# A change to a kernel

A Trainium2 kernel in raw Bass. Each change is traced through the code before it is run; then its result is given, and at the end why.

## The inputs

From the reference program:

~~~python
kernel_name = 'mk_seq_postln_d1_jaxref_r8_8e675a'
~~~

The reference program's inputs, by name, type and shape:

~~~text
L0_attn_x: float32 [4, 512, 256]
L0_attn_Wq: float32 [256, 256]
L0_attn_bq: float32 [256]
L0_attn_Wk: float32 [256, 256]
L0_attn_bk: float32 [256]
L0_attn_Wv: float32 [256, 256]
L0_attn_bv: float32 [256]
L0_attn_Wo: float32 [256, 256]
L0_attn_bo: float32 [256]
L0_ffn_w_gate: float32 [256, 8]
L0_ffn_w_gate_up: float32 [8, 256, 256]
L0_ffn_w_down: float32 [8, 128, 256]
L0_ffn_w_sh_gate_up: float32 [256, 1024]
L0_ffn_w_sh_down: float32 [512, 256]
~~~

## The kernel

This version passes the check below. Parts that the changes do not touch are left out, as marked.

~~~python
from contextlib import ExitStack
import numpy as np
import concourse.bass as bass
from concourse import mybir
F32 = mybir.dt.float32
F32R = mybir.dt.float32r
BF16 = mybir.dt.bfloat16
I32 = mybir.dt.int32
U32 = mybir.dt.uint32
ALU = mybir.AluOpType
ACT = mybir.ActivationFunctionType
AX = mybir.AxisListType
P = 128
NB, SEQ, D = 4, 512, 256
KD = D // P
NH, DH = 16, 16
HB = P // DH
NE, TOPK, IM, IS = 8, 2, 128, 512
CS = IS // P
TB = SEQ // P
T = NB * TB
TOK = NB * SEQ
NT = -(-((TOK * TOPK + NE * (P - 1)) // P) // 4) * 4
# ... lines 24 to 26 left out
AW = KD * 2 * D + KD * D + KD * D
WKV, WQ, WO = 0, KD * 2 * D, KD * 2 * D + KD * D
SH_GU = 0
SH_DN = SH_GU + KD * 2 * IS
EX = SH_DN + CS * D
EX_W = KD * 2 * IM + D
FW = EX + NE * EX_W
CHUNK = 512
NCH = FW // CHUNK
TAG = 2
HEAT = 12
DT = D + TAG
UNIT = 2
EARLY_B = 2
AHEAD = 2
RING = 4
# ... lines 43 to 46 left out
C_ID, C_BLK = 0, P
# ... lines 48 to 56 left out
def build(nc, xT, x, watt, batt, bq, wffn, wgate, consts, out):
# ... lines 58 to 60 left out
    with ctx:
# ... lines 62 to 69 left out
        one_f = sb("one_f", [P, P], F32R)
        b_row = sb("b_row", [P, 3 * D], F32R)
        bq_sb = sb("bq_sb", [P, KD])
        wg_sb = sb("wg_sb", [P, KD, NE])
        wa_hi = sb("wa_hi", [P, AW], F32R)
        wa_lo = sb("wa_lo", [P, AW], F32R)
# ... lines 76 to 81 left out
        x1 = sb("x1", [P, T, DT])
# ... lines 83 to 89 left out
        ot_hi = sb("ot_hi", [P, KD, SEQ], F32R)
        ot_lo = sb("ot_lo", [P, KD, SEQ], F32R)
# ... lines 92 to 120 left out
        dst = sb("dst", [P, NT], U32)
# ... lines 122 to 125 left out
        diag = stage[:, :, :].rearrange("p a (t n) -> p (a t) n", n=P).rearrange("p (t j) n -> p t j n", j=TOPK)
        sg, hf = xt_raw[:, 0], xt_raw[:, 1]
        hh_hi = xt_hi[:, :, :, :].rearrange("p a k n -> p (a k) n")
        hh_lo = xt_lo[:, :, :, :].rearrange("p a k n -> p (a k) n")
        def hh(b):
            if b % 2 == 0:
                return hh_hi, hh_lo
# ... lines 133 to 140 stand in the diff
            return o.rearrange("p (n i j d) -> p n i j d", n=1, i=UNIT, j=TOPK, d=D)
        free = [homes(k_sb[:, :, :].rearrange("p t d -> p (t d)")),
                homes(v_sb[:, :, :, :].rearrange("p t k n -> p (t k n)")[:, 0:TB * D]),
# ... lines 144 to 147 left out
        pair = [free[n % n_pair][:, 0] for n in range(T // UNIT)]
        ident = cst[:, C_ID:C_ID + P]
        blk = cst[:, C_BLK:C_BLK + P]
# ... lines 151 to 158 stand in the diff
        names = """
            heat_ready b_cleared ones_ready bf_ready bias_in bias_ready cst_in small_in
            watt_in0 watt_in0b watt_in1 watt_in2 kvw_split qw_split ow_split
            xt_half_in xt_in0 xt_in1 xhi_half_out xlo_half_out xhi_ready xlo_first xlo_ready
            res_in0 res_in1 res_in2 res_in3 stage_in0 stage_in1 wf_split fill_made spare_in
            kv_mm kv_out q_mm q_out kvp_mm kvm_out num_mm o_out ot_mm ot_hi_out ot_lo_out
            y_mm r_out st_out mom_out nw_out nw_last_out x1_out
# ... lines 166 to 168 left out
            sgu_mm sg_out sh_out shh_out shl_out sdn_mm sres_out
            dst_out xt_e_mm xe_hi_out xe_lo_out egu_mm eg_out eh_out
            eht_mm he_hi_out he_lo_out ey_mm ey_out
            diag_out acc_out bn_out ln_out ln_last_out fin_out fin_last_out stored
            dve_chain pool_chain""".split()
        S = {n: sem(n) for n in names}
        xg_in = [sem(f"xg_in{u}") for u in range(RING)]
        ey_st = [sem(f"ey_st{u}") for u in range(RING)]
        pair_in = [sem(f"pair_in{n}") for n in range(T // UNIT)]
        xt_in = [S["xt_in0"], S["xt_in1"]]
        stage_in = [S["stage_in0"], S["stage_in1"]]
        def rstd(g, link, h):
            va, y, m = nw[:, h, 0, :], nw[:, h, 1, :], nw[:, h, 3, :]
            link(g.tensor_scalar(va, mv[:, h, :, 1], EPS_LN, None, ALU.add),
# ... lines 183 to 187 left out
        def _(sp):
# ... lines 189 to 197 left out
            sp.dma_start(wa_raw[:, WQ:WO], watt[:, WQ:WO]).then_inc(S["watt_in1"], 16)
# ... lines 199 to 201 left out
            sp.dma_start(wa_raw[:, WO:AW], watt[:, WO:AW]).then_inc(S["watt_in2"], 16)
# ... lines 203 to 228 left out
            for e in range(NE):
                pad = sp.value_load(pad_row[0:1, e:e + 1], min_val=0, max_val=SPARE - P)
                sp.dma_start(x_scat[bass.ds(pad, P), :], fill[:, :]).then_inc(S["pads_in"], 16)
# ... lines 232 to 236 left out
            def load_tile(j, u):
                if j >= RING:
                    sp.wait_ge(S["xe_lo_out"], j - RING + 1)
                row = sp.value_load(row_i[0:1, RING - 1 + j:RING + j], min_val=0, max_val=SPARE)
                sp.dma_start(xg[:, u, :], x_scat[bass.ds(row, P), :]).then_inc(xg_in[u], 16)
            for j in range(NT):
                load_tile(j, j % RING)
            for u in range(RING):
                sp.wait_ge(ey_st[u], 16 * (NT // RING))
            for n in range(T // UNIT):
                if n >= n_pair:
                    sp.wait_ge(S["acc_out"], UNIT * (n - n_pair + 1))
# ... lines 249 to 251 left out
            for n in range(T // UNIT):
                done = (n + 1) * UNIT - (T - TB)
                if done <= 0:
                    sp.wait_ge(S["fin_out"], (n + 1) * UNIT)
                else:
                    sp.wait_ge(S["fin_last_out"], done)
                b, t = divmod(n * UNIT, TB)
                sp.dma_start(out[b].rearrange("(t p) d -> p t d", p=P)[:, t:t + UNIT, :],
                             x1[:, n * UNIT:(n + 1) * UNIT, 0:D]).then_inc(S["stored"], 16)
            sp.wait_ge(S["stored"], 16 * (T // UNIT))
        @block.tensor
        def _(pe):
            mm = nc.tensor.matmul
            def split3(o, w_hi, w_lo, m_hi, m_lo, start, stop, **more):
                mm(o, w_hi, m_hi, start=start, stop=False, **more)
                mm(o, w_hi, m_lo, start=False, stop=False, **more)
                return mm(o, w_lo, m_hi, start=False, stop=stop, **more)
            def proj_kv(b, t):
# ... lines 270 to 281 left out
                mm(o, one_f[:, :], b_row[:, 0:2 * D], start=False, stop=True).then_inc(S["kv_mm"], 1)
            def proj_q(b, ms=range(KD)):
                if b == 0:
                    pe.wait_ge(S["qw_split"], 2)
                for m in ms:
# ... lines 287 to 291 left out
                    for k in range(KD):
                        w = slice(WQ + k * D + m * P, WQ + k * D + (m + 1) * P)
                        last = split3(o, wa_hi[:, w], wa_lo[:, w], xt_hi[:, b % 2, k, :], xt_lo[:, b % 2, k, :],
                                      k == 0, k == KD - 1)
                    last.then_inc(S["q_mm"], 1)
            def k_t_v(b):
                pe.wait_ge(S["kv_out"], TB * (b + 1))
                if b >= 1:
                    pe.wait_ge(S["ot_hi_out"], KD * (b - 1) + 1)
                    pe.wait_ge(S["ot_lo_out"], KD * (b - 1) + 1)
                for m in range(KD):
                    o = bank[4][:, m * (P + 1):(m + 1) * (P + 1)]
                    for t in range(TB):
                        last = mm(o, k_sb[:, t, m * P:(m + 1) * P], v_sb[:, t, m, :],
                                  start=(t == 0), stop=(t == TB - 1))
                last.then_inc(S["kvp_mm"], 1)
            def attend(b, ts):
                pe.wait_ge(S["kvm_out"], b + 1)
                pe.wait_ge(S["q_out"], KD * (b + 1))
                for t in ts:
                    if t >= 2:
                        pe.wait_ge(S["o_out"], TB * b + t - 1)
                    elif b >= 1:
                        pe.wait_ge(S["r_out"], TB * b)
                    o = bank[5 + t % 2]
                    for m in range(KD):
                        last = mm(o[:, m * (P + HB):(m + 1) * (P + HB)], q_t[:, m, t * P:(t + 1) * P], kvm[:, m, :],
                                  start=True, stop=True)
                    last.then_inc(S["num_mm"], 1)
            def o_transposed(b):
                if b >= 1:
                    pe.wait_ge(S["ot_lo_out"], KD * b)
# ... lines 324 to 350 stand in the diff
                    pe.wait_ge(S["q_out"], KD * (b + 3))
                for t in range(TB):
                    for m in range(KD):
                        last = nc.tensor.transpose(x1t_bank(b, m)[:, t * P:(t + 1) * P],
                                                   x1[:, b * TB + t, m * P:(m + 1) * P], ident)
                last.then_inc(S["x1t_mm"], 1)
            def router(b):
                pe.wait_ge(S["x1f_out"], KD * (b + 1))
                pe.wait_ge(S["ot_lo_out"], KD * min(b + 2, NB))
                if b >= 1:
                    pe.wait_ge(S["lg_out"], b)
                for t in range(TB):
                    for k in range(KD):
                        last = mm(lg_bank[:, t * NE:(t + 1) * NE], x1_t[:, k, t * P:(t + 1) * P], wg_sb[:, k, :],
                                  start=(k == 0), stop=(k == KD - 1))
# ... lines 366 to 371 stand in the diff
                o = bank[4 if b < 2 else 5][:, 0:(TB + 1) * NE]
                h = hot_m[:, b * TB * NE:(b + 1) * TB * NE]
                mm(o[:, 0:TB * NE], tri[:, :], h, start=True, stop=False, skip_group_check=True)
                for s in range(1, TB + 1):
                    last = mm(o[:, s * NE:], ones[:, :], h[:, 0:(TB + 1 - s) * NE], start=False, stop=(s == TB),
                              skip_group_check=True)
                last.then_inc(S["rank_mm"], 1)
            def shared_gu(b, c, part=None):
                i = b * CS + c
# ... lines 381 to 383 left out
                if i >= 2:
                    pe.wait_ge(S["sh_out"], i - 1)
                for g in range(2) if part is None else (part,):
                    o = bank[2 * (i % 2) + g][:, :]
                    for k in range(KD):
                        w = slice(SH_GU + k * 2 * IS + g * IS + c * P, SH_GU + k * 2 * IS + g * IS + (c + 1) * P)
                        last = split3(o, wf_hi[:, w], wf_lo[:, w], x1t_hi[:, b, k, :], x1t_lo[:, b, k, :],
# ... lines 391 to 418 stand in the diff
                       wa_raw[:, WKV + k * 2 * D:WKV + (k + 1) * 2 * D], start=(k == 0), stop=False)
                def bias(t):
                    mm(first_bank[t][:, :], one_f[:, :], b_row[:, 0:2 * D], start=False, stop=True
                       ).then_inc(S["kv_mm"], 1)
                pe.wait_ge(S["xt_half_in"], 16)
                for k in range(KD):
                    pe.wait_ge(S["watt_in0" if k == 0 else "watt_in0b"], 16)
                    for t in range(TB // 2):
                        product(t, k)
                pe.wait_ge(xt_in[0], 16)
                for k in range(KD):
                    product(TB // 2, k)
                pe.wait_ge(S["ones_ready"], 2)
                pe.wait_ge(S["bias_ready"], 1)
                for t in range(TB // 2 + 1):
                    bias(t)
                for k in range(KD):
                    product(TB - 1, k)
                bias(TB - 1)
            pe.wait_ge(S["heat_ready"], 1)
            for _ in range(HEAT):
                mm(bank[7][:, :], heat[:, 0:P], heat[:, :], start=True, stop=True)
            first_kv()
            pe.wait_ge(S["xhi_ready"], 1)
# ... lines 443 to 449 stand in the diff
                more = b + 1 < NB
                k_t_v(b)
                if more:
# ... lines 453 to 499 left out
            shared_gu(2, 0)
            shared_dn(1, 0)
            shared_dn(1, 1)
# ... lines 503 to 509 stand in the diff
            def experts_of(q):
                word = pe.value_load(te_i[0:1, bass.ds(q, 1)], min_val=0, max_val=(1 << (E_BITS * WORD_TILES)) - 1)
                return [(word >> (E_BITS * n)) & (NE - 1) for n in range(WORD_TILES)]
            ex_hi, ex_lo = (o[:, EX:].rearrange("p (e n) -> p e n", e=NE) for o in (wf_hi, wf_lo))
            def e_gate_up(j, u, e):
                pe.wait_ge(S["xe_lo_out"], j + 1)
# ... lines 516 to 530 stand in the diff
            pe.wait_ge(S["wf_split"], 2 * NCH)
            expert0, expert1, expert2 = experts_of(0)[RING - 1:]
# ... lines 533 to 552 stand in the diff
            experts = experts_of(WORDS - 1)
            for s in range(NT - 2, NT + 1):
                if s + 1 < NT:
                    e_gate_up(s + 1, (s + 1) % RING, experts[s - NT + RING])
                if s < NT:
                    e_h_transposed(s, s % RING)
                e_down(s - 1, (s - 1) % RING, experts[s - NT + 2])
            pe.wait_ge(S["he_lo_out"], NT)
            for c in range(AHEAD, CS):
                shared_gu(2, c)
            for c in range(CS - 1):
                shared_gu(3, c)
            pe.wait_ge(S["ey_out"], NT)
            pe.wait_ge(S["diag_out"], TB * TOPK)
# ... lines 567 to 572 stand in the diff
        def _(act):
            copy, activation = nc.scalar.copy, nc.scalar.activation
            HS = SEQ // 2
# ... lines 576 to 584 left out
            def split_x_hi(b):
# ... lines 586 to 588 left out
                for k in range(KD):
                    last = copy(xt_hi[:, b % 2, k, :], xt_raw[:, b % 2, k, :])
                last.then_inc(S["xhi_ready"], 1)
            def kv_out(b, t):
# ... lines 593 to 595 left out
                o = first_bank[t] if b == 0 else bank[t % 2]
                activation(k_sb[:, t, :], o[:, 0:D], ACT.Relu, scale=cst[:, C_DEC + t:C_DEC + t + 1])
                copy(v_sb[:, t, :, 0:P], o[:, D:2 * D].rearrange("p (k n) -> p k n", k=KD)).then_inc(S["kv_out"], 1)
            def q_out(b, ms=range(KD)):
                for m in ms:
                    act.wait_ge(S["q_mm"], KD * b + m + 1)
                    if b >= 1:
# ... lines 603 to 612 stand in the diff
                    act.wait_ge(S["nw_last_out"], 1)
                else:
                    act.wait_ge(S["nw_out"], b + 1)
                for t in range(TB):
                    r = x1[:, b * TB + t, 0:D]
                    activation(r, r, ACT.Identity, scale=nw[:, b, 1, t:t + 1], bias=nw[:, b, 3, t:t + 1]
                               ).then_inc(S["x1_out"], 1)
            def x1f_out(b):
# ... lines 621 to 624 left out
                for m in range(KD):
                    copy(x1_t[:, m, :], x1t_bank(b, m)[:, :]).then_inc(S["x1f_out"], 1)
                act.wait_ge(S["x1f_out"], KD * (b + 1))
                for m in range(KD):
                    copy(x1t_hi[:, b, m, :], x1_t[:, m, :]).then_inc(S["x1hi_out"], 1)
            def shared_sg(b, c):
                i = b * CS + c
                act.wait_ge(S["sgu_mm"], i + 1)
                if i >= 2:
                    act.wait_ge(S["sh_out"], i - 1)
                activation(sg[:, i % 2, :], bank[2 * (i % 2)][:, :], ACT.Silu).then_inc(S["sg_out"], 1)
            def shared_hh(b, c):
                i = b * CS + c
                act.wait_ge(S["sh_out"], i + 1)
                if c == 0 and b == 1:
                    act.wait_ge(S["y_mm"], T)
                if c == 0 and b >= 2:
                    act.wait_ge(S["sdn_mm"], 2 * (b - 1))
                copy(hh(b)[0][:, c, :], hf[:, i % 2, :]).then_inc(S["shh_out"], 1)
            for h, (loaded, done) in enumerate(((S["xt_half_in"], S["xhi_half_out"]), (xt_in[0], S["xhi_ready"]))):
                n = slice(h * SEQ // 2, (h + 1) * SEQ // 2)
                act.wait_ge(loaded, 16)
                copy(xt_hi[:, 0, :, n], xt_raw[:, 0, :, n]).then_inc(done, 1)
# ... lines 648 to 655 left out
            for b in range(NB - 1):
# ... lines 657 to 666 left out
                else:
                    q_out(b + 1)
                    ot_hi_out(b)
# ... lines 670 to 676 left out
            ot_hi_out(NB - 1)
# ... lines 678 to 688 left out
            for c in range(1, CS):
# ... lines 690 to 693 left out
            activation(warm[:, 1:2], warm[:, 0:1], ACT.Silu)
            for c in range(AHEAD):
                shared_sg(2, c)
# ... lines 697 to 744 stand in the diff
                    e_h_hi(s, s % RING)
                e_y(s - 1, (s - 1) % RING, (s - 1) // RING)
            def apply_norm(b, t):
                act.wait_ge(S["ln_out"], b + 1)
                r = x1[:, b * TB + t, 0:D]
                activation(r, r, ACT.Identity, scale=nw[:, b, 1, t:t + 1], bias=nw[:, b, 3, t:t + 1]
                           ).then_inc(S["fin_out"], 1)
            for b, c in [(2, c) for c in range(AHEAD, CS)] + [(3, c) for c in range(CS)]:
                shared_sg(b, c)
                shared_hh(b, c)
            for b in range(NB - 1):
                for t in range(TB):
                    apply_norm(b, t)
        @block.vector
        def _(dve):
# ... lines 760 to 766 left out
            def split_w(at, n):
                raw = wa_raw[:, at:at + n]
                link(v.tensor_copy(wa_hi[:, at:at + n], raw))
                return v.tensor_tensor(wa_lo[:, at:at + n], raw, wa_hi[:, at:at + n].bitcast(F32), ALU.subtract)
# ... lines 771 to 776 left out
            v.memset(one_f[32:33, :].bitcast(F32), 1.0).then_inc(S["ones_ready"], 1)
            v.memset(ones[:, :], 1.0).then_inc(S["ones_ready"], 1)
            def split_first_x_lo(h, made, done):
                dve.wait_ge(made, 1)
                n = slice(h * SEQ // 2, (h + 1) * SEQ // 2)
                v.tensor_tensor(xt_lo[:, 0, :, n], xt_raw[:, 0, :, n], xt_hi[:, 0, :, n].bitcast(F32), ALU.subtract
                                ).then_inc(done, 1)
# ... lines 784 to 797 left out
            for k in range(KD):
                split_w(WO + k * D, D).then_inc(S["ow_split"], 1)
            dve.wait_ge(S["cst_in"], 16)
            v.tensor_copy(tri[:, :], cst[:, C_TRI:C_TRI + P]).then_inc(S["bf_ready"], 1)
            v.memset(cnt[:, 1, :], 1.0)
            link(v.tensor_scalar(base[:, 0, :], cst[:, C_IOTA:C_IOTA + NE], float(REG), None, ALU.mult))
            def kvm_out(b):
# ... lines 805 to 807 left out
                o = bank[4][:, 0:KD * (P + 1)].rearrange("p (m n) -> p m n", m=KD)
# ... lines 809 to 811 left out
            def o_out(b, t):
                dve.wait_ge(S["num_mm"], TB * b + t + 1)
                o = bank[5 + t % 2][:, 0:KD * (P + HB)].rearrange("p (k n) -> p k n", k=KD)
                zt = z[:, t % 2]
# ... lines 816 to 822 stand in the diff
            def ot_lo_out(b):
                if b >= 1:
                    dve.wait_ge(S["y_mm"], TB * b)
                for m in range(KD):
                    dve.wait_ge(S["ot_hi_out"], KD * b + m + 1)
                    v.tensor_tensor(ot_lo[:, m, :], bank[(4, 7)[m]][:, :], ot_hi[:, m, :].bitcast(F32),
                                    ALU.subtract).then_inc(S["ot_lo_out"], 1)
            def moments(b):
                dve.wait_ge(S[f"res_in{b}"], 16)
                def stats(t):
                    dve.wait_ge(S["r_out"], TB * b + t + 1)
                    v.bn_stats(stat[:, t, :], x1[:, b * TB + t, 0:D]).then_inc(S["st_out"], 1)
                for t in range(TB):
                    dve.wait_ge(S["y_mm"], TB * b + t + 1)
                    r = x1[:, b * TB + t, 0:D]
                    v.tensor_tensor(r, bank[5 + t % 2][:, 0:D], r, ALU.add).then_inc(S["r_out"], 1)
# ... lines 839 to 844 left out
            def top_two(b):
                dve.wait_ge(S["lg_mm"], b + 1)
                ts = slice(b * TB, (b + 1) * TB)
                v.tensor_copy(logit[:, ts, :], lg_bank.rearrange("p (t e) -> p t e", t=TB)
                              ).then_inc(S["lg_out"], 1)
                dve.wait_ge(S["lg_out"], b + 1)
                for t in range(b * TB, (b + 1) * TB):
                    link(v.max(top_v[:, t, :], logit[:, t, :]))
                    last = v.max_index(top_i[:, t, :], top_v[:, t, :], logit[:, t, :])
                link(last)
                link(v.tensor_copy(ix_f[:, ts, :], top_i[:, ts, 0:TOPK]))
                es = slice(b * TB * NE, (b + 1) * TB * NE)
                iota = cst[:, C_IOTA:C_IOTA + NE].unsqueeze(1).broadcast_to([P, TB, NE])
                for j in range(TOPK):
                    last = v.tensor_tensor(hot[:, j, es].rearrange("p (t e) -> p t e", t=TB), iota,
                                           ix_f[:, ts, j:j + 1].broadcast_to([P, TB, NE]), ALU.is_equal)
                link(last)
                v.tensor_tensor(hot_m[:, es], hot[:, 0, es], hot[:, 1, es], ALU.add).then_inc(S["hot_out"], 1)
                v.tensor_copy(x1[:, ts, D], cst[:, C_TOK + b * TB:C_TOK + (b + 1) * TB]).then_inc(S["tags_out"], 1)
                v.tensor_copy(x1[:, ts, D + 1], ix_f[:, ts, 0]).then_inc(S["tags_out"], 1)
            def shared_h(b, c):
                i = b * CS + c
                dve.wait_ge(S["sg_out"], i + 1)
                if i >= 2:
                    dve.wait_ge(S["shh_out"], i - 1)
                    dve.wait_ge(S["shl_out"], i - 1)
                v.tensor_tensor(hf[:, i % 2, :], bank[2 * (i % 2) + 1][:, :], sg[:, i % 2, :], ALU.mult
                                ).then_inc(S["sh_out"], 1)
            def shared_lo(b, c):
                i = b * CS + c
                dve.wait_ge(S["shh_out"], i + 1)
                m_hi, m_lo = hh(b)
                v.tensor_tensor(m_lo[:, c, :], hf[:, i % 2, :], m_hi[:, c, :].bitcast(F32), ALU.subtract
                                ).then_inc(S["shl_out"], 1)
            def shared_out(b, h):
                dve.wait_ge(S["sdn_mm"], 2 * b + h + 1)
                r = x1[:, b * TB + 2 * h:b * TB + 2 * h + 2, 0:D]
                if h == 0:
# ... lines 883 to 889 stand in the diff
            def slots(b):
                dve.wait_ge(S["rank_mm"], b + 1)
                o = bank[4 if b < 2 else 5]
                ts, es = slice(b * TB, (b + 1) * TB), slice(b * TB * NE, (b + 1) * TB * NE)
                v.tensor_tensor(base[:, b + 1, :], o[:, TB * NE:(TB + 1) * NE], base[:, b, :], ALU.add)
                ins = v.tensor_tensor(pos[:, es].rearrange("p (t e) -> p t e", t=TB),
                                      o[:, 0:TB * NE].rearrange("p (t e) -> p t e", t=TB),
                                      base[:, b, :].unsqueeze(1).broadcast_to([P, TB, NE]), ALU.add)
# ... lines 898 to 901 left out
                link(v.tensor_reduce(slot_f[:, :, ts], hot[:, :, es].rearrange("p j (t e) -> p j t e", e=NE), AX.X, ALU.add))
                v.tensor_copy(slot[:, :, ts], slot_f[:, :, ts]).then_inc(S["slots_out"], 1)
            def tile_experts():
                c, ct = cnt, cnt_i
                v.tensor_copy(pad_row[:, :], base[:, NB, :]).then_inc(S["pads_out"], 1)
                link(v.tensor_tensor(c[:, 5, :], base[:, NB, :], base[:, 0, :], ALU.subtract))
                link(v.tensor_scalar(ct[:, 0, :], c[:, 5, :], float(P - 1), None, ALU.add))
                link(v.tensor_scalar(ct[:, 1, :], ct[:, 0, :], P.bit_length() - 1, None, ALU.logical_shift_right))
                link(v.tensor_copy(c[:, 0, :], ct[:, 1, :]))
                link(v.tensor_tensor_scan(c[:, 2, :], c[:, 1, :], c[:, 0, :], 0.0, ALU.mult, ALU.add))
# ... lines 912 to 914 left out
                link(v.tensor_tensor(te_n[:, :, :], te_c[:, :, :], c[:, 0, :].unsqueeze(1).broadcast_to([P, NTW, NE]),
                                     ALU.mult),
                     v.tensor_reduce(te_f[:, :], te_c[:, :, :], AX.X, ALU.add))
# ... lines 918 to 991 left out
            dve.wait_ge(S["wf_split"], 2 * NCH)
            for t in range(TB):
                for j in range(TOPK):
                    i = T - TB + t
                    v.tensor_scalar(diag[:, t, j, :], ident, w_top[:, j, i:i + 1], None, ALU.mult
                                    ).then_inc(S["diag_out"], 1)
            def e_x_lo(j, u):
# ... lines 999 to 1032 stand in the diff
                for j in reversed(range(TOPK)):
                    for i in range(n * UNIT, (n + 1) * UNIT):
                        r = x1[:, i, 0:D]
                        ins = v.scalar_tensor_tensor(r, pair[n][:, i % UNIT, j, :], w_top[:, j, i:i + 1], r,
                                                     ALU.mult, ALU.add)
                        if j == 0:
# ... lines 1039 to 1046 stand in the diff
                    if b < EARLY_B:
                        dve.wait_ge(S["acc_out"], b * TB + t + 1)
# ... lines 1049 to 1062 stand in the diff
                shared_h(b, c)
                shared_lo(b, c)
            for c in range(AHEAD, CS):
                h_and_lo(2, c)
# ... lines 1067 to 1073 left out
            last_moments(0, range(TB))
# ... lines 1075 to 1078 left out
            shared_h(3, 3)
            combine(5)
            shared_lo(3, 3)
            last_moments(1, range(TB))
# ... lines 1083 to 1091 stand in the diff
            g = nc.gpsimd
            g.memset(fill[:, 0:D], 0.0).then_inc(S["pool_chain"], 1)
            g.memset(power[:, :, :], -0.5).then_inc(S["pool_chain"], 1)
            pool.wait_ge(S["cst_in"], 16)
# ... lines 1096 to 1104 left out
            def x1_norm(b):
                pool.wait_ge(S["mom_out"], TB * (b + 1))
                rstd(g, link, slice(b, b + 1)).then_inc(S["nw_last_out" if b == NB - 1 else "nw_out"], 1)
            def split_x_lo(b):
                pool.wait_ge(S["xhi_ready"], b + 1)
                for k in range(KD):
                    last = g.tensor_tensor(xt_lo[:, b % 2, k, :], xt_raw[:, b % 2, k, :],
                                           xt_hi[:, b % 2, k, :].bitcast(F32), ALU.subtract)
                last.then_inc(S["xlo_ready"], 1)
            def split_chunk(i):
                pool.wait_ge(stage_in[i % 2], 16 * (i // 2 + 1))
                c = slice(i * CHUNK, (i + 1) * CHUNK)
                g.tensor_copy(wf_hi[:, c], stage[:, i % 2, :]).then_inc(S["wf_split"], 1)
                pool.wait_ge(S["wf_split"], 2 * i + 1)
                g.tensor_tensor(wf_lo[:, c], stage[:, i % 2, :], wf_hi[:, c].bitcast(F32), ALU.subtract
                                ).then_inc(S["wf_split"], 1)
            def x1_lo(b):
                pool.wait_ge(S["x1hi_out"], KD * (b + 1))
                for m in range(KD):
                    g.tensor_tensor(x1t_lo[:, b, m, :], x1_t[:, m, :], x1t_hi[:, b, m, :].bitcast(F32),
                                    ALU.subtract).then_inc(S["x1lo_out"], 1)
            def scatter(b, part):
                if part == 0:
                    pool.wait_ge(S["slots_out"], b + 1)
                    pool.wait_ge(S["tags_out"], 2 * (b + 1))
                    pool.wait_ge(S["x1_out"], TB * (b + 1))
                half = TB // 2
                first = b * TB + part * half
                for t in range(first, first + half):
                    for j in range(TOPK):
                        pool.indirect_dma_start(out=x_scat,
                                                out_offset=bass.IndirectOffsetOnAxis(ap=slot[:, j, t:t + 1], axis=0),
# ... lines 1137 to 1162 stand in the diff
            landed(1, 0)
            scatter(1, 1)
            landed(1, 1)
            scatter(2, 0)
            landed(2, 0)
            scatter(2, 1)
            landed(2, 1)
            scatter(3, 0)
            scatter(3, 1)
            x1_lo(NB - 1)
            def send(j, u):
                pool.wait_ge(S["ey_out"], j + 1)
                pool.wait_ge(S["dst_out"], j + 1)
                pool.indirect_dma_start(out=y_scat, out_offset=bass.IndirectOffsetOnAxis(ap=dst[:, j:j + 1], axis=0),
                                        in_=ey[:, u, :], in_offset=None,
                                        bounds_check=2 * TOK - 1, oob_is_err=False).then_inc(ey_st[u], 16)
            for j in range(NT):
                send(j, j % RING)
            for b in range(NB - 1):
# ... lines 1182 to 1190 stand in the diff
def constants():
    p = np.arange(P)
    c = np.zeros((P, NC_), np.float32)
# ... lines 1194 to 1233 left out
~~~

## The check

Each version is built for the chip and then run in the instruction-level simulator with its race detector on. The run must end, and the outputs must be finite and agree with the reference within bounds. A version can fail by a data race, a semaphore race, a deadlock, NaN or inf, wrong values, a read of memory that it has not written, or a refusal by the build. The simulator fills memory that was never written with NaN and refuses most reads of bytes that still belong to an earlier tile.

## Change 1, to the kernel above

~~~diff
--- before.py
+++ after.py
@@ -133,8 +133,11 @@
             return tuple(w[:, :].rearrange("p (c n) -> p c n", c=CS) for w in (wa_hi, wa_lo))
         xg = o_sb
         ey = x1_t[:, :, :].rearrange("p k (a n) -> p (k a) n", a=2)
-        xe_hi, xe_lo = (o[:, 0, :].rearrange("p (a k n) -> p a k n", a=2, k=KD) for o in (ot_hi, ot_lo))
-        he_hi, he_lo = (o[:, 1, 0:2 * IM].rearrange("p (a n) -> p a n", a=2) for o in (ot_hi, ot_lo))
+        xe_hi, xe_lo = (o[:, :, :].rearrange("p k (a n) -> p (k a) n", a=TB // 2).rearrange(
+            "p a (k n) -> p a k n", k=KD) for o in (ot_hi, ot_lo))
+        he_hi, he_lo = (b_row[:, n * 2 * IM:(n + 1) * 2 * IM].rearrange("p (a n) -> p a n", a=2) for n in range(2))
+        def xe_bank(u):
+            return bank[(4, 7, 3, 6)[u]][:, 0:KD * P]
         eg = q_t[:, 0, 0:2 * IM].rearrange("p (a n) -> p a n", a=2)
         eh = q_t[:, 1, 0:2 * IM].rearrange("p (a n) -> p a n", a=2)
         def homes(o):
@@ -151,8 +154,9 @@
         headm = cst[:, C_HEAD:C_HEAD + HB]
         bank = [ctx.enter_context(nc.psum_tensor(f"bank{i}", [P, 512], F32)) for i in range(8)]
         lg_bank = bank[7][:, 0:TB * NE]
-        def sum_bank(b, h):
-            return bank[(4, 7)[h]] if b == NB - 1 else bank[5 + h]
+        h_bank, y_bank = bank[2], bank[5]
+        def last_sum(t):
+            return bank[(4, 7, 0, 1)[t]][:, 0:D]
         first_bank = [bank[n] for n in (0, 1, 4, 5)]
         def x1t_bank(b, m):
             return bank[(4, 6)[m]] if b == NB - 1 else bank[2 + m]
@@ -324,27 +328,38 @@
                 if b >= 2:
                     pe.wait_ge(S["lg_out"], b - 1)
                     pe.wait_ge(S["base_out"], b - 1)
-                for t in range(TB):
-                    pe.wait_ge(S["o_out"], TB * b + t + 1)
-                    for m in range(KD):
+                for m in range(KD):
+                    for t in range(TB):
+                        if m == 0:
+                            pe.wait_ge(S["o_out"], TB * b + t + 1)
                         last = nc.tensor.transpose(bank[(4, 7)[m]][:, t * P:(t + 1) * P],
                                                    o_sb[:, t, m * P:(m + 1) * P], ident)
-                last.then_inc(S["ot_mm"], 1)
+                    last.then_inc(S["ot_mm"], 1)
             def proj_o(b):
-                pe.wait_ge(S["ot_hi_out"], KD * (b + 1))
-                pe.wait_ge(S["ot_lo_out"], KD * (b + 1))
+                def home(t):
+                    return bank[5 + t % 2][:, 0:D]
+                def bias(t):
+                    mm(home(t), one_f[:, :], b_row[:, 2 * D:3 * D], start=True, stop=False)
+                def product(t, k):
+                    c = slice(t * P, (t + 1) * P)
+                    w = slice(WO + k * D, WO + (k + 1) * D)
+                    return split3(home(t), ot_hi[:, k, c], ot_lo[:, k, c], wa_hi[:, w], wa_lo[:, w], False, k == KD - 1)
+                bias(0)
+                bias(1)
                 if b == 0:
                     pe.wait_ge(S["ow_split"], 2)
-                for t in range(TB):
-                    if t >= 2:
-                        pe.wait_ge(S["r_out"], TB * b + t - 1)
-                    o = bank[5 + t % 2][:, 0:D]
-                    mm(o, one_f[:, :], b_row[:, 2 * D:3 * D], start=True, stop=False)
-                    for k in range(KD):
-                        c = slice(t * P, (t + 1) * P)
-                        w = slice(WO + k * D, WO + (k + 1) * D)
-                        last = split3(o, ot_hi[:, k, c], ot_lo[:, k, c], wa_hi[:, w], wa_lo[:, w], False, k == KD - 1)
-                    last.then_inc(S["y_mm"], 1)
+                for k in range(KD):
+                    pe.wait_ge(S["ot_hi_out"], KD * b + k + 1)
+                    pe.wait_ge(S["ot_lo_out"], KD * b + k + 1)
+                    for t in (0, 1):
+                        last = product(t, k)
+                        if k == KD - 1:
+                            last.then_inc(S["y_mm"], 1)
+                for t in (2, 3):
+                    pe.wait_ge(S["r_out"], TB * b + t - 1)
+                    bias(t)
+                    product(t, 0)
+                    product(t, 1).then_inc(S["y_mm"], 1)
             def x1_transposed(b):
                 pe.wait_ge(S["x1_out"], TB * (b + 1))
                 if b < NB - 2:
@@ -366,6 +381,8 @@
                 last.then_inc(S["lg_mm"], 1)
             def ranks(b):
                 pe.wait_ge(S["hot_out"], b + 1)
+                if b == 0:
+                    pe.wait_ge(S["bf_ready"], 1)
                 if b >= 2:
                     pe.wait_ge(S["r_out"], T)
                     pe.wait_ge(S["base_out"], b)
@@ -391,28 +408,31 @@
                                       k == 0, k == KD - 1)
                 if part != 0:
                     last.then_inc(S["sgu_mm"], 1)
-            def last_rows(o, t):
+            def last_rows(t):
                 i = T - TB + t
+                o = last_sum(t)
+                if t == 2:
+                    pe.wait_ge(S["sh_out"], NB * CS - 1)
                 pe.wait_ge(pair_in[i // UNIT], 16)
                 for j in range(TOPK):
                     mm(o, diag[:, t, j, :], pair[i // UNIT][:, i % UNIT, j, :], start=(j == 0), stop=False)
                 mm(o, ident, x1[:, i, 0:D], start=False, stop=False)
             def shared_dn(b, h):
-                pe.wait_ge(S["shh_out"], CS * (b + 1))
-                pe.wait_ge(S["shl_out"], CS * (b + 1))
+                if h == 0:
+                    pe.wait_ge(S["shh_out"], CS * (b + 1))
+                    pe.wait_ge(S["shl_out"], CS * (b + 1))
                 if b in (1, 2):
                     pe.wait_ge(S["sres_out"], 2 * (b - 1) + h + 1)
                 m_hi, m_lo = hh(b)
                 for t in (2 * h, 2 * h + 1):
-                    o = sum_bank(b, h)[:, (t % 2) * D:(t % 2 + 1) * D]
-                    if b == NB - 1:
-                        last_rows(o, t)
+                    o = last_sum(t) if b == NB - 1 else bank[5 + h][:, (t % 2) * D:(t % 2 + 1) * D]
                     for c in range(CS):
                         w = slice(SH_DN + c * D, SH_DN + (c + 1) * D)
                         n = slice(t * P, (t + 1) * P)
                         last = split3(o, m_hi[:, c, n], m_lo[:, c, n], wf_hi[:, w], wf_lo[:, w],
                                       c == 0 and b < NB - 1, c == CS - 1)
-                last.then_inc(S["sdn_mm"], 1)
+                    if b == NB - 1 or t % 2:
+                        last.then_inc(S["sdn_mm"], 1)
             def first_kv():
                 def product(t, k):
                     mm(first_bank[t][:, :], xt_raw[:, 0, k, t * P:(t + 1) * P],
@@ -443,7 +463,6 @@
             pe.wait_ge(S["xlo_half_out"], 1)
             pe.wait_ge(S["xlo_first"], 1)
             proj_q(0)
-            pe.wait_ge(S["bf_ready"], 1)
             pe.wait_ge(S["cst_in"], 16)
             pe.wait_ge(S["small_in"], 32)
             for b in range(NB):
@@ -503,7 +522,7 @@
             shared_gu(2, 1)
             def e_transposed(j, u, rounds):
                 pe.wait_ge(xg_in[u], 16 * rounds)
-                o = bank[(4, 7)[u % 2]]
+                o = xe_bank(u)
                 for k in range(KD):
                     last = nc.tensor.transpose(o[:, k * P:(k + 1) * P], xg[:, u, k * P:(k + 1) * P], ident)
                 last.then_inc(S["xt_e_mm"], 1)
@@ -516,15 +535,19 @@
                 o = bank[u % 2][:, 0:2 * IM]
                 for k in range(KD):
                     n = slice(k * 2 * IM, (k + 1) * 2 * IM)
-                    last = split3(o, xe_hi[:, u % 2, k, :], xe_lo[:, u % 2, k, :], ex_hi[:, bass.ds(e, 1), n],
+                    last = split3(o, xe_hi[:, u, k, :], xe_lo[:, u, k, :], ex_hi[:, bass.ds(e, 1), n],
                                   ex_lo[:, bass.ds(e, 1), n], k == 0, k == KD - 1)
                 last.then_inc(S["egu_mm"], 1)
             def e_h_transposed(j, u):
                 pe.wait_ge(S["eh_out"], j + 1)
-                nc.tensor.transpose(bank[2 + u % 2][:, 0:P], eh[:, u % 2, :], ident).then_inc(S["eht_mm"], 1)
+                if j >= 1:
+                    pe.wait_ge(S["he_lo_out"], j)
+                nc.tensor.transpose(h_bank[:, 0:P], eh[:, u % 2, :], ident).then_inc(S["eht_mm"], 1)
             def e_down(j, u, e):
                 pe.wait_ge(S["he_lo_out"], j + 1)
-                split3(bank[5 + u % 2][:, 0:D], he_hi[:, u % 2, :], he_lo[:, u % 2, :],
+                if j >= 1:
+                    pe.wait_ge(S["ey_out"], j)
+                split3(y_bank[:, 0:D], he_hi[:, u % 2, :], he_lo[:, u % 2, :],
                        ex_hi[:, bass.ds(e, 1), KD * 2 * IM:], ex_lo[:, bass.ds(e, 1), KD * 2 * IM:],
                        True, True).then_inc(S["ey_mm"], 1)
             pe.wait_ge(S["te_out"], 1)
@@ -533,20 +556,22 @@
             e_transposed(0, 0, 1)
             e_transposed(1, 1, 1)
             pe.wait_ge(S["sh_out"], EARLY_B * CS + AHEAD)
+            e_transposed(2, 2, 1)
             e_gate_up(0, 0, expert0)
-            e_transposed(2, 2, 1)
+            pe.wait_ge(S["sres_out"], EARLY_B * 2)
+            e_transposed(3, 3, 1)
             e_gate_up(1, 1, expert1)
             e_h_transposed(0, 0)
-            e_transposed(3, 3, 1)
+            e_transposed(4, 0, 2)
             e_gate_up(2, 2, expert2)
             e_h_transposed(1, 1)
-            pe.wait_ge(S["sres_out"], EARLY_B * 2)
             e_down(0, 0, expert0)
             for i in range(NT // RING - 1):
                 experts = experts_of(i + 1)
                 for v in range(RING):
                     s = i * RING + (v + 2)
-                    e_transposed(s + 2, v, i + 2)
+                    if s + 3 < NT:
+                        e_transposed(s + 3, (v + 1) % RING, i + 2 + (v + 1) // RING)
                     e_gate_up(s + 1, (v + 3) % RING, experts[v + 2])
                     e_h_transposed(s, (v + 2) % RING)
                     e_down(s - 1, (v + 1) % RING, experts[v])
@@ -567,6 +592,8 @@
             shared_dn(2, 0)
             shared_gu(3, CS - 1)
             shared_dn(2, 1)
+            for t in range(TB):
+                last_rows(t)
             shared_dn(3, 0)
             shared_dn(3, 1)
         @block.scalar
@@ -603,10 +630,10 @@
                         act.wait_ge(S["num_mm"], TB * b)
                     activation(q_t[:, m, :], bank[2 + m][:, :], ACT.Relu, bias=bq_sb[:, m:m + 1]).then_inc(S["q_out"], 1)
             def ot_hi_out(b):
-                act.wait_ge(S["ot_mm"], b + 1)
                 if b >= 1:
                     act.wait_ge(S["y_mm"], TB * b)
                 for m in range(KD):
+                    act.wait_ge(S["ot_mm"], KD * b + m + 1)
                     copy(ot_hi[:, m, :], bank[(4, 7)[m]][:, :]).then_inc(S["ot_hi_out"], 1)
             def x1_apply(b):
                 if b == NB - 1:
@@ -697,48 +724,47 @@
                 shared_hh(2, c)
             def e_x_hi(j, u):
                 act.wait_ge(S["xt_e_mm"], j + 1)
-                copy(xe_hi[:, u % 2, :, :], bank[(4, 7)[u % 2]][:, 0:KD * P].rearrange("p (k n) -> p k n", k=KD)
+                copy(xe_hi[:, u, :, :], xe_bank(u).rearrange("p (k n) -> p k n", k=KD)
                      ).then_inc(S["xe_hi_out"], 1)
             def e_silu(j, u):
                 act.wait_ge(S["egu_mm"], j + 1)
                 activation(eg[:, u % 2, :], bank[u % 2][:, 0:IM], ACT.Silu).then_inc(S["eg_out"], 1)
             def e_h_hi(j, u):
                 act.wait_ge(S["eht_mm"], j + 1)
-                copy(he_hi[:, u % 2, :], bank[2 + u % 2][:, 0:P]).then_inc(S["he_hi_out"], 1)
+                copy(he_hi[:, u % 2, :], h_bank[:, 0:P]).then_inc(S["he_hi_out"], 1)
             def e_y(j, u, rounds):
                 act.wait_ge(S["ey_mm"], j + 1)
                 if rounds is not None:
                     act.wait_ge(ey_st[u], 16 * rounds)
-                copy(ey[:, u, :], bank[5 + u % 2][:, 0:D]).then_inc(S["ey_out"], 1)
+                copy(ey[:, u, :], y_bank[:, 0:D]).then_inc(S["ey_out"], 1)
             act.wait_ge(S["y_mm"], T)
             act.wait_ge(S["lg_mm"], NB)
             act.wait_ge(S["num_mm"], T)
             e_x_hi(0, 0)
             e_x_hi(1, 1)
+            e_x_hi(2, 2)
             e_silu(0, 0)
-            e_x_hi(2, 2)
+            e_x_hi(3, 3)
             e_silu(1, 1)
             e_h_hi(0, 0)
-            e_x_hi(3, 3)
+            e_x_hi(4, 0)
             e_silu(2, 2)
             e_h_hi(1, 1)
             act.wait_ge(S["x1lo_out"], KD * NB)
             e_y(0, 0, None)
             for s in range(2, 2 + RING - 1):
-                e_x_hi(s + 2, (s + 2) % RING)
+                e_x_hi(s + 3, (s + 3) % RING)
                 e_silu(s + 1, (s + 1) % RING)
                 e_h_hi(s, s % RING)
                 e_y(s - 1, s - 1, None)
             with act.Fori(0, NT // RING - 2) as i:
                 for v in range(RING):
                     s = i * RING + (v + RING + 1)
-                    e_x_hi(s + 2, (v + 3) % RING)
+                    e_x_hi(s + 3, v)
                     e_silu(s + 1, (v + 2) % RING)
                     e_h_hi(s, (v + 1) % RING)
                     e_y(s - 1, v, i + 1)
             for s in range(NT - 3, NT + 1):
-                if s + 2 < NT:
-                    e_x_hi(s + 2, (s + 2) % RING)
                 if s + 1 < NT:
                     e_silu(s + 1, (s + 1) % RING)
                 if s < NT:
@@ -816,7 +842,7 @@
                 link(v.tensor_scalar(zt, o[:, :, P:P + HB], cst[:, C_EPS + t:C_EPS + t + 1], None, ALU.add))
                 link(v.reciprocal(zt, zt))
                 if t == 0 and b >= 1:
-                    dve.wait_ge(S["ot_mm"], b)
+                    dve.wait_ge(S["ot_mm"], KD * b)
                 v.tensor_tensor(o_sb[:, t, 0:D].rearrange("p (k h e) -> p k h e", k=KD, h=HB),
                                 o[:, :, 0:P].rearrange("p k (h e) -> p k h e", h=HB),
                                 zt.unsqueeze(3).broadcast_to([P, KD, HB, DH]), ALU.mult).then_inc(S["o_out"], 1)
@@ -883,7 +909,7 @@
                     dve.wait_ge(S[f"scattered{b}"], 16 * TOPK * TB)
                 if b >= EARLY_B:
                     dve.wait_ge(S["acc_out"], b * TB + 2 * h + 2)
-                v.tensor_tensor(r, sum_bank(b, h)[:, :].rearrange("p (i d) -> p i d", i=2), r, ALU.add
+                v.tensor_tensor(r, bank[5 + h][:, :].rearrange("p (i d) -> p i d", i=2), r, ALU.add
                                 ).then_inc(S["sres_out"], 1)
             def gap():
                 v.tensor_tensor(wtmp[:, 0, :], top_v[:, :, 1], top_v[:, :, 0], ALU.subtract).then_inc(S["gap_out"], 1)
@@ -999,34 +1025,37 @@
                 dve.wait_ge(S["xe_hi_out"], j + 1)
                 v.scalar_tensor_tensor(dst[:, bass.ds(j, 1)], xg[:, u, D + 1:DT], te_f[:, bass.ds(j + (RING - 1), 1)],
                                        xg[:, u, D:D + 1], ALU.not_equal, ALU.add).then_inc(S["dst_out"], 1)
-                v.tensor_tensor(xe_lo[:, u % 2, :, :],
-                                bank[(4, 7)[u % 2]][:, 0:KD * P].rearrange("p (k n) -> p k n", k=KD),
-                                xe_hi[:, u % 2, :, :].bitcast(F32), ALU.subtract).then_inc(S["xe_lo_out"], 1)
+                v.tensor_tensor(xe_lo[:, u, :, :], xe_bank(u).rearrange("p (k n) -> p k n", k=KD),
+                                xe_hi[:, u, :, :].bitcast(F32), ALU.subtract).then_inc(S["xe_lo_out"], 1)
             def e_h(j, u):
                 dve.wait_ge(S["eg_out"], j + 1)
                 v.tensor_tensor(eh[:, u % 2, :], bank[u % 2][:, IM:2 * IM], eg[:, u % 2, :], ALU.mult
                                 ).then_inc(S["eh_out"], 1)
             def e_h_lo(j, u):
                 dve.wait_ge(S["he_hi_out"], j + 1)
-                v.tensor_tensor(he_lo[:, u % 2, :], bank[2 + u % 2][:, 0:P], he_hi[:, u % 2, :].bitcast(F32),
+                v.tensor_tensor(he_lo[:, u % 2, :], h_bank[:, 0:P], he_hi[:, u % 2, :].bitcast(F32),
                                 ALU.subtract).then_inc(S["he_lo_out"], 1)
             e_x_lo(0, 0)
             e_x_lo(1, 1)
+            e_x_lo(2, 2)
             e_h(0, 0)
-            e_x_lo(2, 2)
+            e_x_lo(3, 3)
             e_h(1, 1)
             e_h_lo(0, 0)
-            e_x_lo(3, 3)
+            e_x_lo(4, 0)
             e_h(2, 2)
             e_h_lo(1, 1)
-            with dve.Fori(0, NT // RING - 1) as i:
+            with dve.Fori(0, NT // RING - 2) as i:
                 for w in range(RING):
                     s = i * RING + (w + 2)
-                    e_x_lo(s + 2, w)
+                    e_x_lo(s + 3, (w + 1) % RING)
                     e_h(s + 1, (w + 3) % RING)
                     e_h_lo(s, (w + 2) % RING)
-            e_h(NT - 1, (NT - 1) % RING)
-            for s in (NT - 2, NT - 1):
+            for s in range(NT - RING - 2, NT):
+                if s + 3 < NT:
+                    e_x_lo(s + 3, (s + 3) % RING)
+                if s + 1 < NT:
+                    e_h(s + 1, (s + 1) % RING)
                 e_h_lo(s, s % RING)
             def combine(n):
                 dve.wait_ge(pair_in[n], 16)
@@ -1039,8 +1068,6 @@
                             ins.then_inc(S["acc_out"], 1)
                     if j:
                         link(ins)
-            def last_sum(t):
-                return sum_bank(NB - 1, t // 2)[:, (t % 2) * D:(t % 2 + 1) * D]
             def last_moments(b, ts):
                 for t in ts:
                     r = x1[:, b * TB + t, 0:D]
@@ -1049,14 +1076,14 @@
                     elif b < NB - 1:
                         dve.wait_ge(S["sres_out"], 2 * b + t // 2 + 1)
                     else:
-                        dve.wait_ge(S["sdn_mm"], 2 * b + t // 2 + 1)
+                        dve.wait_ge(S["sdn_mm"], 2 * b + t + 1)
                         r = last_sum(t)
                     last = v.bn_stats(stat_end[:, b, t, :], r)
                 link(last)
                 for t in ts:
                     v.bn_aggr(mv[:, b, t, :], stat_end[:, b, t, :]).then_inc(S["bn_out"], 1)
             def apply_norm(b, t):
-                dve.wait_ge(S["ln_last_out"], t // 2 + 1)
+                dve.wait_ge(S["ln_last_out"], max(t, 1))
                 v.tensor_scalar(x1[:, b * TB + t, 0:D], last_sum(t), mv[:, b, t, 0:1], nw[:, b, 1, t:t + 1],
                                 ALU.subtract, ALU.mult).then_inc(S["fin_last_out"], 1)
             def h_and_lo(b, c):
@@ -1083,9 +1110,12 @@
             shared_out(2, 0)
             shared_out(2, 1)
             last_moments(2, range(TB))
-            for h in range(TB // 2):
-                last_moments(3, range(2 * h, 2 * h + 2))
-            for t in range(TB):
+            last_moments(3, range(0, 2))
+            last_moments(3, range(2, 3))
+            for t in range(0, 2):
+                apply_norm(NB - 1, t)
+            last_moments(3, range(3, 4))
+            for t in range(2, TB):
                 apply_norm(NB - 1, t)
         @block.gpsimd
         def _(pool):
@@ -1137,26 +1167,27 @@
                                                 in_=x1[:, t, :], in_offset=None).then_inc(S[f"scattered{b}"], 16)
             def landed(b, part):
                 pool.wait_ge(S[f"scattered{b}"], 16 * TOPK * (TB // 2) * (part + 1))
-            per = -(-NCH // (NB - 1))
             split_x_lo(1)
-            done = 0
-            for b in range(NB - 1):
-                for n in range(per):
-                    if b == 2 and n == 4:
-                        scatter(0, 0)
-                        x1_lo(b - 1)
-                        x1_norm(2)
-                    split_chunk(done)
-                    done += 1
-                    if b == 2 and n == 4:
-                        scatter(0, 1)
-                    if n == 1 and b + 2 < NB:
-                        split_x_lo(b + 2)
-                    if n == 5 and b == 0:
-                        x1_norm(0)
-                    if n == 3 and b == 1:
-                        x1_lo(b - 1)
-                        x1_norm(1)
+            for i in range(0, 4):
+                split_chunk(i)
+            split_x_lo(2)
+            for i in range(4, 7):
+                split_chunk(i)
+            x1_norm(0)
+            for i in range(7, 11):
+                split_chunk(i)
+            split_x_lo(3)
+            for i in range(11, 13):
+                split_chunk(i)
+            x1_lo(0)
+            x1_norm(1)
+            for i in range(13, NCH):
+                split_chunk(i)
+            scatter(0, 0)
+            x1_lo(1)
+            x1_norm(2)
+            scatter(0, 1)
+            landed(0, 1)
             scatter(1, 0)
             x1_lo(NB - 2)
             x1_norm(3)
@@ -1182,9 +1213,8 @@
                 pool.wait_ge(S["bn_out"], (b + 1) * TB)
                 rstd(g, link, slice(b, b + 1)).then_inc(S["ln_out"], 1)
             b = NB - 1
-            for h in range(TB // 2):
-                ts = slice(2 * h, 2 * h + 2)
-                pool.wait_ge(S["bn_out"], b * TB + 2 * h + 2)
+            for ts in (slice(0, 2), slice(2, 3), slice(3, 4)):
+                pool.wait_ge(S["bn_out"], b * TB + ts.stop)
                 link(g.tensor_scalar(nw[:, b, 0, ts], mv[:, b, ts, 1], EPS_LN, None, ALU.add))
                 g.tensor_tensor(nw[:, b, 1, ts], nw[:, b, 0, ts], power[:, b, ts], ALU.pow
                                 ).then_inc(S["ln_last_out"], 1)
~~~

### Trace

1. Hunks in order.
- Views: xe_hi/xe_lo now cover all of ot_hi/ot_lo, he_hi/he_lo move to b_row, and xe_bank(u) is new.
- h_bank is 2, y_bank is 5, last_sum is (4,7,0,1), and sum_bank is gone.
- PE: o_transposed runs m outside with ot_mm twice per batch. proj_o puts its bias first and k outside. bf_ready moves to ranks(0).
- last_rows is hoisted out of shared_dn, and sdn_mm counts per t for b=3. Expert transposes run one tile further ahead.
- ACT and DVE: the same skew; ot_mm waits are rescaled; the tail norm is in three parts.
- Pool: chunk order is flattened, landed(0,1) is added, and there are three ln_last slices.

2. Shapes. ot_hi is [P,2,512]; `p k (a n) -> p (k a) n` with a=2 gives [P,4,256], then [P,4,2,128]. Four slots fill it exactly. b_row is [P,768]; he takes 0:256 and 256:512, leaving 512:768 for the output bias. Does anything still need columns 0:512? K/V bias matmuls read them. That wait also ends ot_hi/ot_lo reads before e_x_hi(0).

3. o_transposed. Batch b adds to ot_mm 2b+1 (bank 4 done), then 2b+2 (bank 7 done). ot_hi_out waits `KD * b + m + 1`, the right one. At t=0, o_out waits `KD * b`, so both transposes of batch b-1 have read o_sb. ACT reads bank 4 while PE writes bank 7: different banks. The m=0 pass waits every o_out, so m=1 needs no wait. Any ot_mm wait in omitted lines cannot be checked.

4. proj_o. bias(0) and bias(1) write banks 5 and 6 before any ot wait. Could DVE still read the attention numerators there? o_transposed(b) waited `o_out` to TB*b+4, and those are the reads. The earlier batch's results are covered by attend's r_out >= TB*b. The calls between o_transposed and proj_o are omitted. Product k waits hi and lo >= 2b+k+1. For k=1, t=0 then t=1 increments y_mm; t=2 waits r_out TB*b+1 (bank 5 read) and t=3 waits +2 (bank 6 read). start=True clears only one bank, so the interleaved groups in 5 and 6 keep their bits. The two bias matmuls use b_row and one_f, whose waits are in first_kv.

5. bf_ready. tri is first read in ranks, where the wait now stands; ones is covered by ones_ready 2. Did the old wait also cover a write such as v_sb's ones column? Its writer is in omitted lines, so this remains a small exposure.

6. Expert indices, NT=40. PE prologue transposes 0..4. In the loop s=4i+v+2, transposing s+3=4i+v+5 in slot (v+1)%4 with round i+2+(v+1)//4. At s=2 this is tile 5, slot 1, round 2; at s=5, tile 8, slot 0, round 3; at s=36, tile 39, slot 3, round 10. At s=37 it is skipped.
ACT: static s=2..4 does tiles 5..7; Fori s=5..36 does 8..39 in slot v; the tail has only silu, h and y.
DVE: Fori of 8 trips gives s=2..33, tiles 5..36 in slot (w+1)%4; the tail s=34..39 does tiles 37..39, h up to 39 and h_lo up to 39. All counts are 40.

7. Slot reuse in the pipeline.
- xe slot: e_x_hi(s+3) overwrites tile s-1; ACT has already waited egu_mm >= s+1 through silu(s). For tile 4, silu(0) covers it. xe_lo follows xe_hi_out.
- xe bank: e_transposed(s+3) overwrites tile s-1's bank; e_gate_up(s) waited xe_lo_out >= s+1. DVE reads only after ACT finishes.
- h_bank: `he_lo_out >= j` closes both readers of tile j-1. y_bank: `ey_out >= j` closes ACT's.
- he slot: e_h_hi(s) follows e_y(s-2), which waited e_down(s-2). eh: e_h(s+1) follows he_hi_out >= s, after transpose s-1.
- xg: load_tile(4) waits xe_lo_out 1, and DVE's xe_lo follows the dst read of the same slot.

8. Entry into banks 3, 6 and 2. Bank 3 was last used by shared_gu i=9; sh_out >= 10 precedes e_transposed(2). Bank 6 held shared_dn(1,1); sres_out >= 4 precedes e_transposed(3). Does that early wait deadlock? It depends on shared_out(1,1), which needs scattered1. The DVE expert sequence is contiguous, so shared_out(1) is in omitted earlier lines, before e_x_lo(0). Tile loads already depend on the scatters. No cycle is visible. Bank 2 is covered by sh_out 10 too.

9. Deadlock among the stages: PE h_transposed(s) needs h_lo(s-1), which DVE issues before x_lo(s+3). e_down(s-1) needs e_y(s-2), which ACT issues before x_hi(s+3). The e_y rounds are unchanged. The order is consistent.

10. Tail. Is last_rows in banks 4, 7, 0, 1 safe? Banks 4 and 7 held xe tiles 36 and 37, already consumed by gate-up. Banks 0 and 1 held shared_gu i=14, and t=2 waits sh_out 15. i=15 uses 2 and 3. shared_dn(2) uses 5 and 6, after ey_out NT and e_gate_up(39)'s wait on xe_lo_out. Four open groups lie in four banks, and shared_dn(3) continues with start False and ends with stop.
pair_in[6] and [7] wait on acc_out from combines; combine(5) follows shared_h(3,3), whose shared_gu(3,3) is ahead of last_rows. No combine waits on shared_dn(3).

11. Counts: sdn_mm is 6 after batch 2, then 7..10; last_moments waits 6+t+1. The earlier shared_out waits reach 6. ln_last_out rises 1,2,3 after bn_out 14,15,16; max(t,1) gives 1,1,2,3. DVE runs aggregate 3 before apply 2, so no cycle. fin_last_out 2 and 4 match the stores. x1 rows are overwritten only after sdn_mm for that t, hence after PE reads them.

12. Pool. FW=3072+6144=9216, so NCH=18; 4+3+4+2+5=18 chunks. Order of the non-chunk work is unchanged: x_lo 2, norm 0, x_lo 3, x1_lo 0, norm 1, scatter(0,0), x1_lo 1, norm 2, scatter(0,1). Chunks move ahead of some of it. Could SP withhold chunk 6 until norm(0)? Its interleaving is omitted; the printed split_chunk depends only on stage_in. landed(0,1) waits 128, and eight scatters give 128.

13. Weighing: no printed fault. The riskiest new access is the early bias in banks 5 and 6, closed by o_transposed's o_out wait; next is bank 6 for tile 3, closed by sres_out. Residual risk is the moved bf_ready and SP's unseen stage order. The forecast is a pass.

Verdict before the run: it passes the check (chance of passing: 83 in 100).

### Result

The version passed the check. It also gave the right result on a Trainium2 chip.

## Why change 1 passed

A near version failed with a data race:

~~~text
PsumBankConflict: PSUM bank conflict (core 0): DVE READ(bank4) and the earlier PE WRITE(bank4) both use PSUM bank 4, partitions 0-31, and nothing orders them: the earlier instruction is PE instruction #1300 and engine DVE is only synchronized with PE instructions through #1288.
Prior Instruction I-4002 :  PE Matmult out=[dt.float32@bank4_set+256:[[512, 128], [1, 256]]] in=[dt.float32r@wf_hi_set+2816:[[9216, 128], [1, 256]], dt.float32r@wa_lo_set+1664:[[2048, 128], [1, 128]]] start_tensor_calc=False stop_tensor_calc=True tile_size=(128, 128) tile_position=(0, 0)  update:S[sdn_mm]++1
[cut]
~~~

From that version to this one (the hunks that bear on the fault; one other is left out):

~~~diff
--- before.py
+++ after.py
@@ -156,6 +156,6 @@
         lg_bank = bank[7][:, 0:TB * NE]
         h_bank, y_bank = bank[2], bank[5]
-        def sum_bank(b, h):
-            return bank[(4, 7)[h]] if b == NB - 1 else bank[5 + h]
+        def last_sum(t):
+            return bank[(4, 7, 0, 1)[t]][:, 0:D]
         first_bank = [bank[n] for n in (0, 1, 4, 5)]
         def x1t_bank(b, m):
@@ -411,10 +411,11 @@
             def last_rows(t):
                 i = T - TB + t
-                o = sum_bank(NB - 1, t // 2)[:, (t % 2) * D:(t % 2 + 1) * D]
+                o = last_sum(t)
+                if t == 2:
+                    pe.wait_ge(S["sh_out"], NB * CS - 1)
                 pe.wait_ge(pair_in[i // UNIT], 16)
                 for j in range(TOPK):
-                    mm(o, diag[:, t, j, :], pair[i // UNIT][:, i % UNIT, j, :], start=(j == 0 and t % 2 == 0),
-                       stop=False, skip_group_check=True)
-                mm(o, ident, x1[:, i, 0:D], start=False, stop=False, skip_group_check=True)
+                    mm(o, diag[:, t, j, :], pair[i // UNIT][:, i % UNIT, j, :], start=(j == 0), stop=False)
+                mm(o, ident, x1[:, i, 0:D], start=False, stop=False)
             def shared_dn(b, h):
                 if h == 0:
@@ -425,10 +426,10 @@
                 m_hi, m_lo = hh(b)
                 for t in (2 * h, 2 * h + 1):
-                    o = sum_bank(b, h)[:, (t % 2) * D:(t % 2 + 1) * D]
+                    o = last_sum(t) if b == NB - 1 else bank[5 + h][:, (t % 2) * D:(t % 2 + 1) * D]
                     for c in range(CS):
                         w = slice(SH_DN + c * D, SH_DN + (c + 1) * D)
                         n = slice(t * P, (t + 1) * P)
                         last = split3(o, m_hi[:, c, n], m_lo[:, c, n], wf_hi[:, w], wf_lo[:, w],
-                                      c == 0 and b < NB - 1, c == CS - 1, skip_group_check=b == NB - 1)
+                                      c == 0 and b < NB - 1, c == CS - 1)
                     if b == NB - 1 or t % 2:
                         last.then_inc(S["sdn_mm"], 1)
@@ -1068,6 +1069,4 @@
                     if j:
                         link(ins)
-            def last_sum(t):
-                return sum_bank(NB - 1, t // 2)[:, (t % 2) * D:(t % 2 + 1) * D]
             def last_moments(b, ts):
                 for t in ts:
~~~

The easiest place to break is the tail. Change 1 raises `sdn_mm` once per row tile for the last batch, and DVE reads tile t after `dve.wait_ge(S["sdn_mm"], 2 * b + t + 1)`, while PE goes straight on to tile t+1. That is safe only if the two tiles lie in different banks.

`return bank[(4, 7, 0, 1)[t]][:, 0:D]` gives each tile its own bank. For the two new homes, 0 and 1, `pe.wait_ge(S["sh_out"], NB * CS - 1)` waits until `shared_gu` product 14 has been read.

The near version kept `sum_bank`, so tiles 0 and 1 shared bank 4. After `sdn_mm` reached 7, DVE read columns 0:256 while PE wrote columns 256:512. The message shows this: the PE write is at `bank4_set+256` and updates `sdn_mm`. DVE is synchronized through #1288 and the write is #1300. The gap of 12 is one tile's `CS` times three products. The DVE operand's columns are not printed, so naming tile 0's read is likely.

The deciding rule is in the PSUM page and the message: two engines may not touch one bank and quadrant at once, even at different columns. The earlier code kept two tiles per bank but signalled once per bank.

The trace in hindsight. The forecast was right. Steps 10 and 11 decided it: four groups in four banks, the `sh_out` 15 wait, and `sdn_mm` 7 to 10. They never joined the two, so the reason one bank per tile is required (DVE reads tile t while PE writes t+1) went unsaid.

Steps 3, 4, 5, 8 and 12 each left a doubt on omitted lines, and step 10's claim about `pair_in` rests on them too. The passing run shows no failure there for the check's input; the chip run adds a right result on the chip.

To carry over. When a completion count on a PSUM result is made finer, check that the reader it releases early does not share a bank and quadrant with the writes that follow; disjoint columns are not enough.
